# Hand-synchronised raw-engine kernel for a three-hop graph diffusion layer with residual and layer norm, pipelined across batches on all five engines

A Trainium2 kernel in raw Bass, reviewed for correctness before it was run.

## The reference

~~~python
import numpy as np
import jax
import jax.numpy as jnp
def _softmax(x, axis=-1):
    return jax.nn.softmax(x, axis=axis)
def _gelu(x):
    return jax.nn.gelu(x, approximate=True)
def _silu(x):
    return jax.nn.silu(x)
def _sigmoid(x):
    return jax.nn.sigmoid(x)
def _layernorm(x, axis=-1, eps=1e-05):
    m = jnp.mean(x, axis=axis, keepdims=True)
    v = jnp.var(x, axis=axis, keepdims=True)
    return (x - m) / jnp.sqrt(v + eps)
def _scatter_add(tgt, idx, src, axis=0):
    return tgt.at[idx].add(src)
def _segment_sum(src, seg, n):
    return jax.ops.segment_sum(src, seg, n)
kernel_name = 'mk_adj_resnorm_d1_adj_r2_c54ca4'
def setup_inputs(seed: int=0):
    np.random.seed(seed)
    _w = jnp.asarray
    def _rec_inputs():
        import jax
        import jax.numpy as jnp
        _gk = jax.random.key(seed)
        x = -0.0002928 + 1 * jax.random.normal(jax.random.fold_in(_gk, 1), (16, 512, 256), jnp.float32)
        _w = (1.0 + jnp.arange(512, dtype=jnp.float32)) ** (-0.5)
        _w = _w / _w.mean()
        _pij = jnp.clip(0.0078125 * _w[:, None] * _w[None, :], 0.0, 1.0)
        _a = jax.random.uniform(jax.random.fold_in(_gk, 2), (16, 512, 512)) < _pij
        _a = jnp.logical_or(_a, jnp.swapaxes(_a, -1, -2))
        _a = jnp.logical_or(_a, jnp.eye(512, dtype=bool))
        _af = _a.astype(jnp.float32)
        _af = _af * jax.random.uniform(jax.random.fold_in(_gk, 3), (16, 512, 512), jnp.float32, 0.05, 1)
        adj = _af
        return (x, adj)
    x, adj = _rec_inputs()
    def _L0_gnn_setup():
        import jax, jax.numpy as jnp
        import numpy as np
        B, N, DIN, DOUT, K = (4, 1024, 256, 256, 3)
        key = jax.random.key(seed)
        ks = jax.random.split(key, 8)
        X = jax.random.normal(ks[0], (B, N, DIN), dtype=jnp.float32)
        A = jax.random.uniform(ks[1], (B, N, N), dtype=jnp.float32)
        Wv = jax.random.normal(ks[2], (DIN, DOUT), dtype=jnp.float32) * 0.02
        bv = jax.random.normal(ks[3], (DOUT,), dtype=jnp.float32) * 0.02
        aw = jax.random.normal(ks[4], (2 * DOUT, 1), dtype=jnp.float32) * 0.05
        ab = jax.random.normal(ks[5], (1,), dtype=jnp.float32) * 0.05
        Wk = jax.random.normal(ks[6], (K, DIN, DOUT), dtype=jnp.float32) * 0.02
        bk = jax.random.normal(ks[7], (K, DOUT), dtype=jnp.float32) * 0.02
        return {'X': X, 'A': A, 'Wv': Wv, 'bv': bv, 'aw': aw, 'ab': ab, 'Wk': Wk, 'bk': bk}
    _L0_gnn_all = _L0_gnn_setup()
    _L0_gnn_in = {k: v for k, v in _L0_gnn_all.items() if k in ('Wv', 'bv', 'aw', 'ab', 'Wk', 'bk')}
    del _L0_gnn_all
    return {'x': x, 'adj': adj, 'L0_gnn_Wv': _L0_gnn_in['Wv'], 'L0_gnn_bv': _L0_gnn_in['bv'], 'L0_gnn_aw': _L0_gnn_in['aw'], 'L0_gnn_ab': _L0_gnn_in['ab'], 'L0_gnn_Wk': _L0_gnn_in['Wk'], 'L0_gnn_bk': _L0_gnn_in['bk']}
def reference(x, adj, L0_gnn_Wv, L0_gnn_bv, L0_gnn_aw, L0_gnn_ab, L0_gnn_Wk, L0_gnn_bk):
    import jax
    import jax.numpy as jnp
    def _L0_gnn_ref(X, A, Wv, bv, aw, ab, Wk, bk):
        import jax, jax.numpy as jnp
        import numpy as np
        B, N, DIN, DOUT, K = (4, 1024, 256, 256, 3)
        d = Wv.shape[1]
        Xw = X @ Wv + bv
        sj = Xw @ aw[:d, 0]
        si = Xw @ aw[d:, 0]
        e = jax.nn.leaky_relu(sj[:, None, :] + si[:, :, None] + ab[0], negative_slope=0.2)
        alpha_matrix = A * jnp.exp(e)
        transition = alpha_matrix / (jnp.sum(alpha_matrix, axis=-1, keepdims=True) + 1e-12)
        H = jnp.zeros(X.shape[:-1] + (d,), dtype=X.dtype)
        Xk = X
        for k in range(Wk.shape[0]):
            H = H + Xk @ Wk[k] + bk[k]
            Xk = jnp.einsum('bij,bjd->bid', transition, Xk)
        return jax.nn.relu(H)
    x = _layernorm(x + _L0_gnn_ref(x, adj, L0_gnn_Wv, L0_gnn_bv, L0_gnn_aw, L0_gnn_ab, L0_gnn_Wk, L0_gnn_bk), axis=-1)
    return x
_drawn_inputs = setup_inputs
def setup_inputs(seed=0):
    import zlib
    import numpy as np
    out = dict(_drawn_inputs(seed))
    spreads = {}
    factors = {'L0_gnn_Wv': 3.424, 'L0_gnn_bv': 21.532, 'L0_gnn_aw': 3.482}
    for name, (base, spread) in spreads.items():
        noise = np.random.default_rng([zlib.crc32(name.encode()), seed]).standard_normal(out[name].shape)
        drawn = base * np.exp(spread * noise) if base else spread * noise
        out[name] = jnp.asarray(drawn.astype(out[name].dtype))
    for name, factor in factors.items():
        out[name] = (out[name] * factor).astype(out[name].dtype)
    return out
~~~

## The kernel

A first version; none has passed the check yet.

The kernel computes the attention-weighted three-hop graph layer by Horner's rule, so that only two products with the transition matrix are needed, then adds the residual and layer-normalises. Matrix products run in float32r, with each operand split into a high and a low part to stay close to fp32 accuracy. The two attention dot products are folded into the weight matrix as extra columns, and the row sum comes from a column of ones. While batch b goes through its hops, the features and attention of batch b+1 and the transposes of batch b+2 are interleaved, ordered by counting semaphores inside per-engine loops.

~~~python
from collections import namedtuple
from contextlib import ExitStack
from concourse import mybir
ALU = mybir.AluOpType
ACT = mybir.ActivationFunctionType
F32 = mybir.dt.float32
F32R = mybir.dt.float32r
P = 128
SLOPE = 0.2
SUM_EPS = 1e-12
VAR_EPS = 1e-5
Batch = namedtuple("Batch", "at pair slot")
def batch(number):
    return Batch(number, number // 2, number % 2)
def in_loop(i, ahead):
    return Batch(2 * i + ahead, i + ahead // 2, ahead % 2)
def gnn_resnorm(nc, x, adj, Wv, bv, aw, ab, Wk, bk, out):
    B, N, D = x.shape
    HOPS = Wk.shape[0]
    NT = N // P
    DT = D // P
    WA = 2 * D
    WB = D + 2
    assert N == 4 * P and D == 2 * P and HOPS == 3 and B % 2 == 0
    with ExitStack() as ctx:
        def sb(name, shape, dt=F32):
            return ctx.enter_context(nc.sbuf_tensor(name, shape, dt))
        def psum(name, shape):
            return ctx.enter_context(nc.psum_tensor(name, shape, F32))
        def sem(name):
            return ctx.enter_context(nc.semaphore(name))
        hop_ps = psum("hop_ps", [P, 2, 512])
        feat_ps = psum("feat_ps", [P, 2, 512])
        adj_ps = psum("adj_ps", [P, 2, 512])
        xt_ps = psum("xt_ps", [P, 2, 512])
        ident = sb("ident", [P, P])
        minus_half = sb("minus_half", [P, NT])
        w_raw = sb("w_raw", [P, DT, WA + WB])
        w_high = sb("w_high", [P, DT, WA + WB], F32R)
        w_low = sb("w_low", [P, DT, WA + WB], F32R)
        wv_sb = sb("wv_sb", [P, DT, D])
        aw_row = sb("aw_row", [P, 2, D])
        bv_row = sb("bv_row", [P, D])
        bk_row = sb("bk_row", [P, HOPS, D])
        ab_col = sb("ab_col", [P, 1])
        scratch = sb("scratch", [P, D])
        dots = sb("dots", [P, 4])
        bias_row = sb("bias_row", [P, WB])
        x_in = sb("x_in", [P, 2, NT, D])
        x_res = sb("x_res", [P, 2, NT, D])
        a_in = sb("a_in", [P, 2, NT, N])
        xt_high = sb("xt_high", [P, DT, N], F32R)
        xt_low = sb("xt_low", [P, DT, N], F32R)
        xw0 = sb("xw0", [P, 2, NT, WB])
        xw1 = sb("xw1", [P, NT, D])
        g2_high = sb("g2_high", [P, NT, D + 2], F32R)
        g2_low = sb("g2_low", [P, NT, D], F32R)
        expo = sb("expo", [P, NT, N])
        alpha = sb("alpha", [P, NT, N])
        alpha_high = sb("alpha_high", [P, 2, NT, N], F32R)
        alpha_low = sb("alpha_low", [P, 2, NT, N], F32R)
        rowsum = sb("rowsum", [P, NT])
        inv_sum = sb("inv_sum", [P, NT])
        g1 = sb("g1", [P, NT, D])
        g1_high = sb("g1_high", [P, NT, D], F32R)
        g1_low = sb("g1_low", [P, NT, D], F32R)
        h = sb("h", [P, 2, D])
        y = sb("y", [P, 2, NT, D])
        stats = sb("stats", [P, NT, 6])
        moments = sb("moments", [P, 2, NT, 2])
        neg_mean = sb("neg_mean", [P, NT])
        variance = sb("variance", [P, NT])
        inv_std = sb("inv_std", [P, 2, NT])
        shift = sb("shift", [P, 2, NT])
        ident_zeroed = sem("ident_zeroed")
        ident_made = sem("ident_made")
        ones_made = sem("ones_made")
        wv_loaded = sem("wv_loaded")
        wk_loaded = sem("wk_loaded")
        rows_loaded = sem("rows_loaded")
        dots_made = sem("dots_made")
        w_folded = sem("w_folded")
        w_high_made = sem("w_high_made")
        w_split = sem("w_split")
        x_loaded = [sem(f"x_loaded{s}") for s in range(2)]
        a_loaded = [sem(f"a_loaded{s}") for s in range(2)]
        stored = [sem(f"stored{s}") for s in range(2)]
        xt_turned = sem("xt_turned")
        featB_done = sem("featB_done")
        featA_done = sem("featA_done")
        si_spread = sem("si_spread")
        adj_turned = sem("adj_turned")
        hop1_done = sem("hop1_done")
        hop2_done = sem("hop2_done")
        xt_high_made = sem("xt_high_made")
        g2_high_made = sem("g2_high_made")
        lrelu_done = sem("lrelu_done")
        expo_done = sem("expo_done")
        alpha_high_made = sem("alpha_high_made")
        g1_high_made = sem("g1_high_made")
        normalised = sem("normalised")
        xt_split = sem("xt_split")
        feat_out = [sem(f"feat_out{s}") for s in range(2)]
        hop_out = [sem(f"hop_out{s}") for s in range(2)]
        alpha_made = [sem(f"alpha_made{s}") for s in range(2)]
        rowsum_made = sem("rowsum_made")
        inv_sum_made = sem("inv_sum_made")
        y_made = sem("y_made")
        stats_made = sem("stats_made")
        moments_made = sem("moments_made")
        variance_made = sem("variance_made")
        inv_std_made = sem("inv_std_made")
        shift_made = sem("shift_made")
        res_kept = sem("res_kept")
        alpha_split = sem("alpha_split")
        g1_split = sem("g1_split")
        x_d = x.rearrange("b (t p) d -> b p t d", p=P)
        a_d = adj.rearrange("b (t p) j -> b p t j", p=P)
        out_d = out.rearrange("b (t p) d -> b p t d", p=P)
        wk_d = Wk.rearrange("k (t p) e -> k p t e", p=P)
        wv_d = Wv.rearrange("(t p) e -> p t e", p=P)
        block = ctx.enter_context(nc.Block())
        @block.sync
        def _(sp):
            def load_x(n):
                sp.dma_start(x_in[:, n.slot], x_d[n.at]).then_inc(x_loaded[n.slot], 16)
            def load_a(n):
                sp.dma_start(a_in[:, n.slot], a_d[n.at]).then_inc(a_loaded[n.slot], 16)
            def store(b):
                sp.wait_ge(normalised, 4 * (b.at + 1))
                sp.dma_start(out_d[b.at], y[:, b.slot]).then_inc(stored[b.slot], 16)
            load_x(batch(0))
            load_a(batch(0))
            load_x(batch(1))
            load_a(batch(1))
            with sp.Fori(0, B // 2 - 1) as i:
                for ahead in range(2):
                    b, m = in_loop(i, ahead), in_loop(i, ahead + 2)
                    sp.wait_ge(xt_turned, DT * (b.at + 1))
                    sp.wait_ge(res_kept, b.at + 1)
                    load_x(m)
                    sp.wait_ge(adj_turned, NT * (b.at + 1))
                    load_a(m)
                    store(b)
            store(batch(B - 2))
            store(batch(B - 1))
            for s in range(2):
                sp.wait_ge(stored[s], 16 * (B // 2))
        @block.tensor
        def _(pe):
            def turn_x(m, dt):
                if dt == 0:
                    pe.wait_ge(x_loaded[m.slot], 16 * (m.pair + 1))
                    pe.wait_ge(lrelu_done, NT * m.at)
                else:
                    pe.wait_ge(xt_split, DT * m.at)
                for t in range(NT):
                    mm = pe.transpose(xt_ps[:, dt, t * P:(t + 1) * P],
                                      x_in[:, m.slot, t, dt * P:(dt + 1) * P], ident[:, :])
                mm.then_inc(xt_turned, 1)
            def split_product(ps, c0, c1, t):
                for dt in range(DT):
                    xh = xt_high[:, dt, t * P:(t + 1) * P]
                    xl = xt_low[:, dt, t * P:(t + 1) * P]
                    pe.matmul(ps, xh, w_high[:, dt, c0:c1], start=(dt == 0), stop=False)
                    pe.matmul(ps, xh, w_low[:, dt, c0:c1], start=False, stop=False)
                    mm = pe.matmul(ps, xl, w_high[:, dt, c0:c1], start=False, stop=(dt == DT - 1))
                return mm
            def features_b(n, t):
                if t == 0:
                    pe.wait_ge(xt_split, DT * (n.at + 1))
                pe.wait_ge(feat_out[t % 2], 4 * n.at + t // 2)
                split_product(feat_ps[:, t % 2, 0:WB], WA, WA + WB, t).then_inc(featB_done, 1)
            def features_a(n, t):
                pe.wait_ge(feat_out[t % 2], 4 * n.at + 2 + t // 2)
                split_product(feat_ps[:, t % 2, 0:WA], 0, WA, t).then_inc(featA_done, 1)
            def spread_si(n):
                pe.wait_ge(feat_out[0], 4 * n.at + 2)
                pe.wait_ge(feat_out[1], 4 * n.at + 2)
                for t in range(NT):
                    mm = pe.transpose(xt_ps[:, 0, t * P:(t + 1) * P],
                                      xw0[:, n.slot, t, D + 1:D + 2].to_broadcast([P, P]), ident[:, :])
                mm.then_inc(si_spread, 1)
            def turn_adj(n, j):
                if j == 0:
                    pe.wait_ge(a_loaded[n.slot], 16 * (n.pair + 1))
                pe.wait_ge(alpha_made[j % 2], 2 * n.at + j // 2)
                for t in range(NT):
                    mm = pe.transpose(adj_ps[:, j % 2, t * P:(t + 1) * P],
                                      a_in[:, n.slot, t, j * P:(j + 1) * P], ident[:, :])
                mm.then_inc(adj_turned, 1)
            def hop1(b, t):
                if t == 0:
                    pe.wait_ge(alpha_split, NT * (b.at + 1))
                    pe.wait_ge(feat_out[0], 4 * (b.at + 1))
                    pe.wait_ge(feat_out[1], 4 * (b.at + 1))
                pe.wait_ge(hop_out[t % 2], 4 * b.at + t // 2)
                ps = hop_ps[:, t % 2, :]
                for j in range(NT):
                    ah = alpha_high[:, b.slot, j, t * P:(t + 1) * P]
                    al = alpha_low[:, b.slot, j, t * P:(t + 1) * P]
                    pe.matmul(ps[:, 0:D + 2], ah, g2_high[:, j, :], start=(j == 0), stop=False)
                    pe.matmul(ps[:, 0:D], ah, g2_low[:, j, :], start=False, stop=False)
                    mm = pe.matmul(ps[:, 0:D + 2], al, g2_high[:, j, :], start=False, stop=(j == NT - 1))
                mm.then_inc(hop1_done, 1)
            def hop2(b, t):
                if t == 0:
                    pe.wait_ge(g1_split, NT * (b.at + 1))
                pe.wait_ge(hop_out[t % 2], 4 * b.at + 2 + t // 2)
                ps = hop_ps[:, t % 2, 0:D]
                for j in range(NT):
                    ah = alpha_high[:, b.slot, j, t * P:(t + 1) * P]
                    al = alpha_low[:, b.slot, j, t * P:(t + 1) * P]
                    pe.matmul(ps, ah, g1_high[:, j, :], start=(j == 0), stop=False)
                    pe.matmul(ps, ah, g1_low[:, j, :], start=False, stop=False)
                    mm = pe.matmul(ps, al, g1_high[:, j, :], start=False, stop=(j == NT - 1))
                mm.then_inc(hop2_done, 1)
            def iteration(b, n=None, m=None):
                for t in range(NT):
                    hop1(b, t)
                    if n:
                        features_b(n, t)
                if n:
                    features_a(n, 0)
                    spread_si(n)
                    features_a(n, 1)
                    features_a(n, 2)
                    turn_adj(n, 0)
                    features_a(n, 3)
                    turn_adj(n, 1)
                hop2(b, 0)
                if n:
                    turn_adj(n, 2)
                hop2(b, 1)
                if n:
                    turn_adj(n, 3)
                if m:
                    turn_x(m, 0)
                hop2(b, 2)
                if m:
                    turn_x(m, 1)
                hop2(b, 3)
            pe.wait_ge(ident_made, 1)
            n = batch(0)
            turn_x(n, 0)
            turn_x(n, 1)
            pe.wait_ge(w_split, 1)
            for t in range(NT):
                features_b(n, t)
            features_a(n, 0)
            spread_si(n)
            for t in range(1, NT):
                features_a(n, t)
            for j in range(NT):
                turn_adj(n, j)
            turn_x(batch(1), 0)
            turn_x(batch(1), 1)
            pe.wait_ge(ones_made, 1)
            with pe.Fori(0, B // 2 - 1) as i:
                for ahead in range(2):
                    iteration(in_loop(i, ahead), in_loop(i, ahead + 1), in_loop(i, ahead + 2))
            iteration(batch(B - 2), batch(B - 1))
            iteration(batch(B - 1))
        @block.scalar
        def _(act):
            def high_x(m, dt):
                act.wait_ge(xt_turned, DT * m.at + dt + 1)
                act.copy(xt_high[:, dt, :], xt_ps[:, dt, :]).then_inc(xt_high_made, 1)
            def high_g2(n, t):
                act.wait_ge(featA_done, NT * n.at + t + 1)
                act.copy(g2_high[:, t, 0:D], feat_ps[:, t % 2, 0:D]).then_inc(g2_high_made, 1)
            def exponent(n, j):
                if j == 0:
                    act.wait_ge(si_spread, n.at + 1)
                    act.wait_ge(alpha_made[0], 2 * n.at)
                    act.wait_ge(alpha_made[1], 2 * n.at)
                act.activation(expo[:, j, :], xt_ps[:, 0, :], ACT.Prelu,
                               bias=xw0[:, n.slot, j, D:D + 1], alpha=SLOPE).then_inc(lrelu_done, 1)
                act.wait_ge(lrelu_done, NT * n.at + j + 1)
                act.activation(expo[:, j, :], expo[:, j, :], ACT.Exp).then_inc(expo_done, 1)
            def high_alpha(n, j):
                act.wait_ge(alpha_made[j % 2], 2 * n.at + j // 2 + 1)
                act.copy(alpha_high[:, n.slot, j, :], alpha[:, j, :]).then_inc(alpha_high_made, 1)
            def high_g1(b, t):
                if t == 0:
                    act.wait_ge(hop2_done, NT * b.at)
                act.wait_ge(hop_out[t % 2], 4 * b.at + t // 2 + 1)
                act.copy(g1_high[:, t, :], g1[:, t, :]).then_inc(g1_high_made, 1)
            def normalise(b):
                act.wait_ge(shift_made, b.at + 1)
                for t in range(NT):
                    act.activation(y[:, b.slot, t, :], y[:, b.slot, t, :], ACT.Identity,
                                   bias=shift[:, b.slot, t:t + 1],
                                   scale=inv_std[:, b.slot, t:t + 1]).then_inc(normalised, 1)
            def iteration(b, n=None, m=None):
                for t in range(NT):
                    high_g1(b, t)
                if n:
                    high_g2(n, 0)
                    exponent(n, 0)
                    high_g2(n, 1)
                    exponent(n, 1)
                    high_g2(n, 2)
                    exponent(n, 2)
                    high_alpha(n, 0)
                    high_g2(n, 3)
                    exponent(n, 3)
                    for j in range(1, NT):
                        high_alpha(n, j)
                if m:
                    high_x(m, 0)
                    high_x(m, 1)
                normalise(b)
            act.dma_start(wv_sb[:, :, :], wv_d).then_inc(wv_loaded, 16)
            act.dma_start(aw_row[:, :, :].rearrange("p m e -> p (m e)"),
                          aw.rearrange("e o -> (o e)").partition_broadcast(P)).then_inc(rows_loaded, 16)
            act.dma_start(bv_row[:, :], bv.partition_broadcast(P)).then_inc(rows_loaded, 16)
            act.dma_start(ab_col[:, :], ab.partition_broadcast(P)).then_inc(rows_loaded, 16)
            for c, k in enumerate((2, 1, 0)):
                act.dma_start(w_raw[:, :, c * D:(c + 1) * D], wk_d[k]).then_inc(wk_loaded, 16)
            act.dma_start(bk_row[:, :, :].rearrange("p k e -> p (k e)"),
                          bk.rearrange("k e -> (k e)").partition_broadcast(P)).then_inc(rows_loaded, 16)
            n = batch(0)
            high_x(n, 0)
            high_x(n, 1)
            act.wait_ge(w_folded, 1)
            act.copy(w_high[:, :, :], w_raw[:, :, :]).then_inc(w_high_made, 1)
            high_g2(n, 0)
            for j in range(NT):
                exponent(n, j)
                if j + 1 < NT:
                    high_g2(n, j + 1)
            for j in range(NT):
                high_alpha(n, j)
            high_x(batch(1), 0)
            high_x(batch(1), 1)
            with act.Fori(0, B // 2 - 1) as i:
                for ahead in range(2):
                    iteration(in_loop(i, ahead), in_loop(i, ahead + 1), in_loop(i, ahead + 2))
            iteration(batch(B - 2), batch(B - 1))
            iteration(batch(B - 1))
        @block.vector
        def _(dve):
            def low_x(m, dt):
                dve.wait_ge(xt_high_made, DT * m.at + dt + 1)
                dve.tensor_tensor(xt_low[:, dt, :], xt_ps[:, dt, :], xt_high[:, dt, :].bitcast(F32),
                                  ALU.subtract).then_inc(xt_split, 1)
            def keep_xw0(n, t):
                dve.wait_ge(featB_done, NT * n.at + t + 1)
                dve.tensor_tensor(xw0[:, n.slot, t, :], feat_ps[:, t % 2, 0:WB], bias_row[:, :],
                                  ALU.add).then_inc(feat_out[t % 2], 1)
            def split_g2(n, t):
                dve.wait_ge(featA_done, NT * n.at + t + 1)
                dve.tensor_copy(xw1[:, t, :], feat_ps[:, t % 2, D:2 * D])
                dve.wait_ge(g2_high_made, NT * n.at + t + 1)
                dve.tensor_tensor(g2_low[:, t, :], feat_ps[:, t % 2, 0:D], g2_high[:, t, 0:D].bitcast(F32),
                                  ALU.subtract).then_inc(feat_out[t % 2], 1)
            def make_alpha(n, j):
                if j == 0:
                    dve.wait_ge(alpha_split, NT * n.at)
                dve.wait_ge(adj_turned, NT * n.at + j + 1)
                dve.wait_ge(expo_done, NT * n.at + j + 1)
                dve.tensor_tensor(alpha[:, j, :], adj_ps[:, j % 2, :], expo[:, j, :],
                                  ALU.mult).then_inc(alpha_made[j % 2], 1)
            def leave_hop1(b, t):
                if t == 0:
                    dve.wait_ge(g1_split, NT * b.at)
                dve.wait_ge(hop1_done, NT * b.at + t + 1)
                dve.tensor_scalar(rowsum[:, t:t + 1], hop_ps[:, t % 2, D:D + 1], SUM_EPS, None,
                                  ALU.add).then_inc(rowsum_made, 1)
                dve.wait_ge(rowsum_made, NT * b.at + t + 1)
                dve.reciprocal(inv_sum[:, t:t + 1], rowsum[:, t:t + 1]).then_inc(inv_sum_made, 1)
                dve.wait_ge(inv_sum_made, NT * b.at + t + 1)
                dve.scalar_tensor_tensor(out=g1[:, t, :], in0=hop_ps[:, t % 2, 0:D],
                                         scalar=inv_sum[:, t:t + 1], in1=xw1[:, t, :],
                                         op0=ALU.mult, op1=ALU.add).then_inc(hop_out[t % 2], 1)
            def leave_hop2(b, t):
                dve.wait_ge(hop2_done, NT * b.at + t + 1)
                dve.scalar_tensor_tensor(out=h[:, t % 2, :], in0=hop_ps[:, t % 2, 0:D],
                                         scalar=inv_sum[:, t:t + 1], in1=xw0[:, b.slot, t, 0:D],
                                         op0=ALU.mult, op1=ALU.add).then_inc(hop_out[t % 2], 1)
            def add_residual(b, t):
                if t == 0:
                    dve.wait_ge(stored[b.slot], 16 * b.pair)
                    dve.wait_ge(res_kept, b.at + 1)
                dve.wait_ge(hop_out[t % 2], 4 * b.at + 2 + t // 2 + 1)
                dve.scalar_tensor_tensor(out=y[:, b.slot, t, :], in0=h[:, t % 2, :], scalar=0.0,
                                         in1=x_res[:, b.slot, t, :], op0=ALU.max,
                                         op1=ALU.add).then_inc(y_made, 1)
                dve.wait_ge(y_made, NT * b.at + t + 1)
                dve.bn_stats(stats[:, t, :], y[:, b.slot, t, :]).then_inc(stats_made, 1)
            def gather_moments(b):
                dve.wait_ge(stats_made, NT * (b.at + 1))
                for t in range(NT):
                    last = dve.bn_aggr(moments[:, b.slot, t, :], stats[:, t, :])
                last.then_inc(moments_made, 1)
            def iteration(b, n=None, m=None):
                for t in range(NT):
                    leave_hop1(b, t)
                    if n:
                        keep_xw0(n, t)
                if n:
                    split_g2(n, 0)
                    split_g2(n, 1)
                    split_g2(n, 2)
                    make_alpha(n, 0)
                    split_g2(n, 3)
                    make_alpha(n, 1)
                leave_hop2(b, 0)
                add_residual(b, 0)
                if n:
                    make_alpha(n, 2)
                leave_hop2(b, 1)
                add_residual(b, 1)
                if n:
                    make_alpha(n, 3)
                if m:
                    low_x(m, 0)
                leave_hop2(b, 2)
                add_residual(b, 2)
                if m:
                    low_x(m, 1)
                leave_hop2(b, 3)
                add_residual(b, 3)
                gather_moments(b)
            n = batch(0)
            dve.memset(bias_row[:, D + 1:D + 2], 0.0)
            dve.wait_ge(wv_loaded, 16)
            dve.wait_ge(rows_loaded, 4 * 16)
            made = 0
            for half in range(2):
                for dt in range(DT):
                    made += 1
                    dve.tensor_tensor_reduce(scratch[:, :], wv_sb[:, dt, :], aw_row[:, half, :], 1.0, 0.0,
                                             ALU.mult, ALU.add,
                                             w_raw[:, dt, WA + D + half:WA + D + half + 1]).then_inc(dots_made, 1)
                    dve.wait_ge(dots_made, made)
                made += 1
                dve.tensor_tensor_reduce(scratch[:, :], bv_row[:, :], aw_row[:, half, :], 1.0, 0.0,
                                         ALU.mult, ALU.add, dots[:, half:half + 1]).then_inc(dots_made, 1)
                dve.wait_ge(dots_made, made)
            dve.tensor_tensor(dots[:, 2:3], dots[:, 0:1], dots[:, 1:2], ALU.add).then_inc(dots_made, 1)
            dve.tensor_tensor(scratch[:, :], bk_row[:, 0, :], bk_row[:, 1, :], ALU.add).then_inc(dots_made, 1)
            dve.wait_ge(dots_made, made + 2)
            dve.tensor_tensor(bias_row[:, D:D + 1], dots[:, 2:3], ab_col[:, :], ALU.add)
            dve.wait_ge(wk_loaded, 3 * 16)
            dve.tensor_tensor(bias_row[:, 0:D], scratch[:, :], bk_row[:, 2, :], ALU.add).then_inc(w_folded, 1)
            dve.wait_ge(w_folded, 1)
            low_x(n, 0)
            low_x(n, 1)
            dve.wait_ge(w_high_made, 1)
            dve.tensor_tensor(w_low[:, :, :], w_raw[:, :, :], w_high[:, :, :].bitcast(F32),
                              ALU.subtract).then_inc(w_split, 1)
            for t in range(NT):
                keep_xw0(n, t)
            for t in range(NT):
                split_g2(n, t)
            for j in range(NT):
                make_alpha(n, j)
            low_x(batch(1), 0)
            low_x(batch(1), 1)
            with dve.Fori(0, B // 2 - 1) as i:
                for ahead in range(2):
                    iteration(in_loop(i, ahead), in_loop(i, ahead + 1), in_loop(i, ahead + 2))
            iteration(batch(B - 2), batch(B - 1))
            iteration(batch(B - 1))
        @block.gpsimd
        def _(pool):
            def low_g1(b, t):
                pool.wait_ge(g1_high_made, NT * b.at + t + 1)
                pool.tensor_tensor(g1_low[:, t, :], g1[:, t, :], g1_high[:, t, :].bitcast(F32),
                                   ALU.subtract).then_inc(g1_split, 1)
            def keep_residual(n):
                pool.wait_ge(x_loaded[n.slot], 16 * (n.pair + 1))
                pool.tensor_copy(x_res[:, n.slot], x_in[:, n.slot]).then_inc(res_kept, 1)
            def low_alpha(n, j):
                pool.wait_ge(alpha_high_made, NT * n.at + j + 1)
                pool.tensor_tensor(alpha_low[:, n.slot, j, :], alpha[:, j, :],
                                   alpha_high[:, n.slot, j, :].bitcast(F32),
                                   ALU.subtract).then_inc(alpha_split, 1)
            def norm_factors(b):
                pool.wait_ge(moments_made, b.at + 1)
                pool.tensor_scalar(neg_mean[:, :], moments[:, b.slot, :, 0], -1.0, None, ALU.mult)
                pool.tensor_scalar(variance[:, :], moments[:, b.slot, :, 1], VAR_EPS, None,
                                   ALU.add).then_inc(variance_made, 1)
                pool.wait_ge(variance_made, b.at + 1)
                pool.tensor_tensor(inv_std[:, b.slot, :], variance[:, :], minus_half[:, :],
                                   ALU.pow).then_inc(inv_std_made, 1)
                pool.wait_ge(inv_std_made, b.at + 1)
                pool.tensor_tensor(shift[:, b.slot, :], neg_mean[:, :], inv_std[:, b.slot, :],
                                   ALU.mult).then_inc(shift_made, 1)
            def iteration(b, n=None):
                for t in range(NT):
                    low_g1(b, t)
                if n:
                    pool.wait_ge(y_made, NT * b.at)
                    keep_residual(n)
                    for j in range(NT):
                        low_alpha(n, j)
                norm_factors(b)
            pool.memset(minus_half[:, :], -0.5)
            pool.memset(ident[:, :], 0.0).then_inc(ident_zeroed, 1)
            pool.wait_ge(ident_zeroed, 1)
            pool.affine_select(out=ident[:, :], in_=ident[:, :], compare_op=ALU.not_equal, fill=1.0,
                               base=0, pattern=[[-1, P]], channel_multiplier=1).then_inc(ident_made, 1)
            pool.memset(g2_high[:, :, D:D + 2].bitcast(F32), 1.0).then_inc(ones_made, 1)
            n = batch(0)
            keep_residual(n)
            for j in range(NT):
                low_alpha(n, j)
            with pool.Fori(0, B // 2 - 1) as i:
                for ahead in range(2):
                    iteration(in_loop(i, ahead), in_loop(i, ahead + 1))
            iteration(batch(B - 2), batch(B - 1))
            iteration(batch(B - 1))
_INS = ["x", "adj", "L0_gnn_Wv", "L0_gnn_bv", "L0_gnn_aw", "L0_gnn_ab", "L0_gnn_Wk", "L0_gnn_bk"]
def kernel(**inputs):
    import numpy as _np
    import concourse.bacc as _bacc
    from concourse import mybir as _mybir
    from concourse.bass_utils import run_bass_kernel_spmd as _run
    nc = _bacc.Bacc("TRN2", target_bir_lowering=False, num_devices=1)
    arrays, args = {}, []
    for name in _INS:
        a = _np.ascontiguousarray(inputs[name])
        arrays[f"in_{name}_dram"] = a
        args.append(nc.dram_tensor(f"in_{name}_dram", a.shape, _mybir.dt.from_np(a.dtype), kind="ExternalInput").ap())
    shape = arrays["in_x_dram"].shape
    args.append(nc.dram_tensor("out_0_dram", shape, _mybir.dt.float32, kind="ExternalOutput").ap())
    gnn_resnorm(nc, *args)
    r = _run(nc, [arrays], core_ids=[0])
    return r.results[0]["out_0_dram"]
~~~

## The check

The check is the build for the chip, then a run in the instruction-level simulator with its race detector on. The run must end, and the outputs must be finite and agree with the reference within bounds. The ways it can end:

A. it passes
B. a data race: two accesses to the same memory (SBUF, PSUM or DRAM) that nothing orders, a PSUM bank conflict among them
C. a semaphore race: a wait that different increments can meet, or an increment or clear that is not ordered with a wait and can change what the wait sees
D. deadlock or hang: instructions wait on each other for ever, whether the build finds the cycle, the simulator stops, or the run times out
E. NaN or inf turns up in an output or on the way
F. wrong values: finite, but they differ from the reference by more than the check allows
G. a read of memory that was never written or still holds another tile's data, or an access out of bounds
H. the build refuses the kernel: no space, an operand or instruction that the hardware rules do not allow, or a check of the builder such as low-precision accumulation
I. the chip stops the program with an error

## The review, before the run

**PSUM banks.** Four tensors of `[P, 2, 512]` fp32 fill exactly eight banks, so each middle index is one bank.
- `hop_ps`: PE writes and DVE reads. `hop_out[s]` rises four times per batch, matching waits `4b + t//2` and `4b + 2 + t//2`. Safe.
- `adj_ps`: PE writes and DVE reads, with two `alpha_made[s]` increments per batch. Safe.
- `xt_ps`: ACT copies, then DVE subtracts after `xt_high_made`. Bank 0 is reused for `spread_si` only after `xt_split`, and for the next x only after `lrelu_done >= NT * m.at`. Safe.
- `feat_ps`, first use: only DVE drains it in `keep_xw0`. Safe.
- `feat_ps`, second use: this is the doubtful place.
  - After `featA_done`, ACT runs `act.copy(g2_high[:, t, 0:D], feat_ps[:, t % 2, 0:D])`.
  - DVE waits for the same `featA_done` and runs `dve.tensor_copy(xw1[:, t, :], feat_ps[:, t % 2, D:2 * D])`.
  - `dve.wait_ge(g2_high_made, ...)` stands after that copy, so it orders only the later subtract.

The columns are disjoint, but 512 fp32 are one 2 KiB bank and both engines use all 128 partitions. The Trainium skill, "PSUM — Partial Sum Buffer", counts a ScalarE read against a VectorE read in one bank and quadrant as a collision, even at disjoint columns.

The overlap is real on the first trip. After `features_a(0, 0)`, ACT is already parked on `featA_done`. DVE has at most `keep_xw0(0, 3)` left before its copy. No semaphore separates the two, and the pattern repeats for every t of every batch. Moving the `g2_high_made` wait above the copy would close it.

**Counts and loops.** The loops cover b = 0..13 and the tails 14 and 15. `feat_out[s]` gains two from `keep_xw0` and two from `split_g2` per batch, matching waits `4n + t//2` and `4n + 2 + t//2`. Each compute semaphore has one incrementing engine. `rows_loaded` and `wk_loaded` are awaited only at full totals, 64 and 48. Input and output DMA semaphores are per slot with one transfer in flight.

**Deadlock.** Iteration b was walked on every engine. ACT's `high_alpha(n, 0)` needs `make_alpha(n, 0)`, which follows `split_g2(n, 2)`, whose `high_g2(n, 2)` ACT has already issued. `turn_x(m, 0)` needs x of b+2, which SP loads after `res_kept >= b + 1` from the Pool's previous iteration. No cycle was found.

**Buffer reuse.**
- `g2_high`, `g2_low` and `xw1` are single. They are rewritten after `featA_done`, which follows all of `hop1(b)` on PE; PE's `feat_out` waits before `features_a` cover DVE's own reads.
- `alpha_high`/`alpha_low`: the slot from b-1 is free because `high_g1(b, 0)` waits `hop2_done >= NT * b`.
- `x_in` needs `xt_turned` and `res_kept`; `x_res` needs `y_made`; `y` needs `stored`.
- `moments`, `neg_mean` and `shift` are ordered through the next batch's `g1_high_made` and `g1_split`.

**Same-engine reads.** `rowsum`, `inv_sum`, `h`, `y`, `expo`, `variance` and the folded columns each have a semaphore wait between write and read. Unmarked writes such as `neg_mean` precede a marked instruction on the same engine.

**Layout and numerics.** `alpha[j, i]` is already the stationary layout, and `sj` is the partition bias. Summed `bk` enters only the last term, matching the reference. Diagonal entries keep row sums positive, exponents stay far from overflow, and three split products are adequate. The ones columns are written before PE reads them.

**Space and build.** SBUF use is about 160 KiB per partition. No DVE instruction takes two PSUM tensors, and Pool touches none. Remaining build doubts are the fp32 view used to memset float32r ones, and the Pool `pow`.

The least trust belongs to `split_g2` beside `high_g2`. The main uncertainty is whether the detector counts two reads of one bank as a conflict.

A 27%, B 50%, C 3%, D 3%, E 1%, F 3%, G 2%, H 10%, I 1%

Forecast: B.

## The result

The version failed with a data race.

~~~text
PsumBankConflict: PSUM bank conflict (core 0): Activation READ(feat_ps) and the earlier DVE READ(feat_ps) both use PSUM bank 2, partitions 0-31, and nothing orders them: the earlier instruction is DVE instruction #25 and engine Activation is only synchronized with DVE instructions through #23. Two engines may not access one 2048-byte PSUM bank within the same 32-partition quadrant at the same time, reads included and whether or not their bytes overlap (here partitions 0-127 on DVE and 0-127 on Activation): the bank is one single-ported RAM per partition and the hardware does not arbitrate. On trn2 the NEFF runs to completion and NRT reports TRAINIUM_NC_ERROR_TYPE_PSUM_COLLISION (NRT_EXEC_COMPLETED_WITH_ERR, code 1004), a colliding read can return corrupted data and a colliding Activation or DVE write is mostly dropped; measured for every pairing of a PE write, an Activation read or write and a DVE read or write in one block, clean across quadrants and across banks. Order the two with a semaphore wait, or put them on different banks. (neuron-cc's scheduler fences such pairs, in a pass concourse does not run; Tile serializes the accesses to each PSUM bank.)
Prior Instruction I-1305 : DVE TensorCopy wait:S[featA_done]>=1 out=[dt.float32@xw1_set:[[1024, 128], [1, 256]]] in=[dt.float32@feat_ps_set+256:[[1024, 128], [1, 256]]] 
Current Instruction I-1016 : ACT TensorCopy wait:S[featA_done]>=1 out=[dt.float32r@g2_high_set:[[1032, 128], [1, 256]]] in=[dt.float32@feat_ps_set:[[1024, 128], [1, 256]]]  update:S[g2_high_made]++1
~~~

## The repair

A later version passed the same check. Against the failing version:

~~~diff
--- before.py
+++ after.py
@@ -20,7 +20,8 @@
     NT = N // P
     DT = D // P
     WA = 2 * D
-    WB = D + 2
+    WB = D + 4
+    SJ, SJ_REST, SI = D, D + 1, D + 2
     assert N == 4 * P and D == 2 * P and HOPS == 3 and B % 2 == 0
     with ExitStack() as ctx:
         def sb(name, shape, dt=F32):
@@ -35,6 +36,8 @@
         xt_ps = psum("xt_ps", [P, 2, 512])
         ident = sb("ident", [P, P])
         minus_half = sb("minus_half", [P, NT])
+        minus_one = sb("minus_one", [P, NT])
+        var_eps = sb("var_eps", [P, NT])
         w_raw = sb("w_raw", [P, DT, WA + WB])
         w_high = sb("w_high", [P, DT, WA + WB], F32R)
         w_low = sb("w_low", [P, DT, WA + WB], F32R)
@@ -55,6 +58,7 @@
         xw1 = sb("xw1", [P, NT, D])
         g2_high = sb("g2_high", [P, NT, D + 2], F32R)
         g2_low = sb("g2_low", [P, NT, D], F32R)
+        si_slope = sb("si_slope", [P, N])
         expo = sb("expo", [P, NT, N])
         alpha = sb("alpha", [P, NT, N])
         alpha_high = sb("alpha_high", [P, 2, NT, N], F32R)
@@ -94,7 +98,7 @@
         hop2_done = sem("hop2_done")
         xt_high_made = sem("xt_high_made")
         g2_high_made = sem("g2_high_made")
-        lrelu_done = sem("lrelu_done")
+        si_sloped = sem("si_sloped")
         expo_done = sem("expo_done")
         alpha_high_made = sem("alpha_high_made")
         g1_high_made = sem("g1_high_made")
@@ -103,6 +107,7 @@
         feat_out = [sem(f"feat_out{s}") for s in range(2)]
         hop_out = [sem(f"hop_out{s}") for s in range(2)]
         alpha_made = [sem(f"alpha_made{s}") for s in range(2)]
+        scores_made = sem("scores_made")
         rowsum_made = sem("rowsum_made")
         inv_sum_made = sem("inv_sum_made")
         y_made = sem("y_made")
@@ -151,7 +156,7 @@
             def turn_x(m, dt):
                 if dt == 0:
                     pe.wait_ge(x_loaded[m.slot], 16 * (m.pair + 1))
-                    pe.wait_ge(lrelu_done, NT * m.at)
+                    pe.wait_ge(scores_made, NT * m.at)
                 else:
                     pe.wait_ge(xt_split, DT * m.at)
                 for t in range(NT):
@@ -179,7 +184,7 @@
                 pe.wait_ge(feat_out[1], 4 * n.at + 2)
                 for t in range(NT):
                     mm = pe.transpose(xt_ps[:, 0, t * P:(t + 1) * P],
-                                      xw0[:, n.slot, t, D + 1:D + 2].to_broadcast([P, P]), ident[:, :])
+                                      xw0[:, n.slot, t, SI:SI + 1].to_broadcast([P, P]), ident[:, :])
                 mm.then_inc(si_spread, 1)
             def turn_adj(n, j):
                 if j == 0:
@@ -268,16 +273,15 @@
                 act.copy(xt_high[:, dt, :], xt_ps[:, dt, :]).then_inc(xt_high_made, 1)
             def high_g2(n, t):
                 act.wait_ge(featA_done, NT * n.at + t + 1)
-                act.copy(g2_high[:, t, 0:D], feat_ps[:, t % 2, 0:D]).then_inc(g2_high_made, 1)
-            def exponent(n, j):
-                if j == 0:
-                    act.wait_ge(si_spread, n.at + 1)
-                    act.wait_ge(alpha_made[0], 2 * n.at)
-                    act.wait_ge(alpha_made[1], 2 * n.at)
-                act.activation(expo[:, j, :], xt_ps[:, 0, :], ACT.Prelu,
-                               bias=xw0[:, n.slot, j, D:D + 1], alpha=SLOPE).then_inc(lrelu_done, 1)
-                act.wait_ge(lrelu_done, NT * n.at + j + 1)
-                act.activation(expo[:, j, :], expo[:, j, :], ACT.Exp).then_inc(expo_done, 1)
+                act.copy(g2_high[:, t, 0:D], feat_ps[:, t % 2, 0:D])
+                act.copy(xw1[:, t, :], feat_ps[:, t % 2, D:2 * D]).then_inc(g2_high_made, 1)
+            def slope_si(n):
+                act.wait_ge(si_spread, n.at + 1)
+                act.mul(si_slope[:, :], xt_ps[:, 0, :], SLOPE).then_inc(si_sloped, 1)
+            def exponential(n, j):
+                act.wait_ge(scores_made, NT * n.at + j + 1)
+                act.activation(expo[:, j, :], expo[:, j, :], ACT.Exp,
+                               bias=xw0[:, n.slot, j, SJ:SJ + 1]).then_inc(expo_done, 1)
             def high_alpha(n, j):
                 act.wait_ge(alpha_made[j % 2], 2 * n.at + j // 2 + 1)
                 act.copy(alpha_high[:, n.slot, j, :], alpha[:, j, :]).then_inc(alpha_high_made, 1)
@@ -297,16 +301,18 @@
                     high_g1(b, t)
                 if n:
                     high_g2(n, 0)
-                    exponent(n, 0)
+                    slope_si(n)
                     high_g2(n, 1)
-                    exponent(n, 1)
+                    exponential(n, 0)
                     high_g2(n, 2)
-                    exponent(n, 2)
+                    exponential(n, 1)
                     high_alpha(n, 0)
                     high_g2(n, 3)
-                    exponent(n, 3)
-                    for j in range(1, NT):
-                        high_alpha(n, j)
+                    exponential(n, 2)
+                    high_alpha(n, 1)
+                    exponential(n, 3)
+                    high_alpha(n, 2)
+                    high_alpha(n, 3)
                 if m:
                     high_x(m, 0)
                     high_x(m, 1)
@@ -326,10 +332,11 @@
             act.wait_ge(w_folded, 1)
             act.copy(w_high[:, :, :], w_raw[:, :, :]).then_inc(w_high_made, 1)
             high_g2(n, 0)
+            slope_si(n)
+            for t in range(1, NT):
+                high_g2(n, t)
             for j in range(NT):
-                exponent(n, j)
-                if j + 1 < NT:
-                    high_g2(n, j + 1)
+                exponential(n, j)
             for j in range(NT):
                 high_alpha(n, j)
             high_x(batch(1), 0)
@@ -349,12 +356,19 @@
                 dve.wait_ge(featB_done, NT * n.at + t + 1)
                 dve.tensor_tensor(xw0[:, n.slot, t, :], feat_ps[:, t % 2, 0:WB], bias_row[:, :],
                                   ALU.add).then_inc(feat_out[t % 2], 1)
-            def split_g2(n, t):
-                dve.wait_ge(featA_done, NT * n.at + t + 1)
-                dve.tensor_copy(xw1[:, t, :], feat_ps[:, t % 2, D:2 * D])
+            def low_g2(n, t):
                 dve.wait_ge(g2_high_made, NT * n.at + t + 1)
                 dve.tensor_tensor(g2_low[:, t, :], feat_ps[:, t % 2, 0:D], g2_high[:, t, 0:D].bitcast(F32),
                                   ALU.subtract).then_inc(feat_out[t % 2], 1)
+            def score(n, j):
+                if j == 0:
+                    dve.wait_ge(si_sloped, n.at + 1)
+                    dve.wait_ge(alpha_made[0], 2 * n.at)
+                    dve.wait_ge(alpha_made[1], 2 * n.at)
+                dve.scalar_tensor_tensor(out=expo[:, j, :], in0=si_slope[:, :],
+                                         scalar=xw0[:, n.slot, j, SJ_REST:SJ_REST + 1],
+                                         in1=xt_ps[:, 0, :], op0=ALU.add,
+                                         op1=ALU.max).then_inc(scores_made, 1)
             def make_alpha(n, j):
                 if j == 0:
                     dve.wait_ge(alpha_split, NT * n.at)
@@ -390,7 +404,6 @@
                 dve.wait_ge(y_made, NT * b.at + t + 1)
                 dve.bn_stats(stats[:, t, :], y[:, b.slot, t, :]).then_inc(stats_made, 1)
             def gather_moments(b):
-                dve.wait_ge(stats_made, NT * (b.at + 1))
                 for t in range(NT):
                     last = dve.bn_aggr(moments[:, b.slot, t, :], stats[:, t, :])
                 last.then_inc(moments_made, 1)
@@ -400,11 +413,15 @@
                     if n:
                         keep_xw0(n, t)
                 if n:
-                    split_g2(n, 0)
-                    split_g2(n, 1)
-                    split_g2(n, 2)
+                    low_g2(n, 0)
+                    score(n, 0)
+                    score(n, 1)
+                    low_g2(n, 1)
+                    score(n, 2)
+                    score(n, 3)
+                    low_g2(n, 2)
                     make_alpha(n, 0)
-                    split_g2(n, 3)
+                    low_g2(n, 3)
                     make_alpha(n, 1)
                 leave_hop2(b, 0)
                 add_residual(b, 0)
@@ -418,31 +435,37 @@
                     low_x(m, 0)
                 leave_hop2(b, 2)
                 add_residual(b, 2)
+                leave_hop2(b, 3)
+                add_residual(b, 3)
+                dve.wait_ge(stats_made, NT * (b.at + 1))
                 if m:
                     low_x(m, 1)
-                leave_hop2(b, 3)
-                add_residual(b, 3)
                 gather_moments(b)
             n = batch(0)
-            dve.memset(bias_row[:, D + 1:D + 2], 0.0)
+            dve.memset(bias_row[:, SI:WB], 0.0)
+            dve.memset(w_raw[:, :, WA + SI + 1:WA + WB], 0.0)
             dve.wait_ge(wv_loaded, 16)
             dve.wait_ge(rows_loaded, 4 * 16)
             made = 0
-            for half in range(2):
+            for half, column in enumerate((WA + SJ, WA + SI)):
                 for dt in range(DT):
                     made += 1
                     dve.tensor_tensor_reduce(scratch[:, :], wv_sb[:, dt, :], aw_row[:, half, :], 1.0, 0.0,
                                              ALU.mult, ALU.add,
-                                             w_raw[:, dt, WA + D + half:WA + D + half + 1]).then_inc(dots_made, 1)
+                                             w_raw[:, dt, column:column + 1]).then_inc(dots_made, 1)
                     dve.wait_ge(dots_made, made)
                 made += 1
                 dve.tensor_tensor_reduce(scratch[:, :], bv_row[:, :], aw_row[:, half, :], 1.0, 0.0,
                                          ALU.mult, ALU.add, dots[:, half:half + 1]).then_inc(dots_made, 1)
                 dve.wait_ge(dots_made, made)
+            dve.tensor_scalar(w_raw[:, :, WA + SJ_REST], w_raw[:, :, WA + SJ], SLOPE - 1.0, None, ALU.mult)
+            dve.tensor_tensor(scratch[:, :], bk_row[:, 0, :], bk_row[:, 1, :], ALU.add).then_inc(dots_made, 1)
             dve.tensor_tensor(dots[:, 2:3], dots[:, 0:1], dots[:, 1:2], ALU.add).then_inc(dots_made, 1)
-            dve.tensor_tensor(scratch[:, :], bk_row[:, 0, :], bk_row[:, 1, :], ALU.add).then_inc(dots_made, 1)
             dve.wait_ge(dots_made, made + 2)
-            dve.tensor_tensor(bias_row[:, D:D + 1], dots[:, 2:3], ab_col[:, :], ALU.add)
+            dve.tensor_tensor(bias_row[:, SJ:SJ + 1], dots[:, 2:3], ab_col[:, :], ALU.add).then_inc(dots_made, 1)
+            dve.wait_ge(dots_made, made + 3)
+            dve.tensor_scalar(bias_row[:, SJ_REST:SJ_REST + 1], bias_row[:, SJ:SJ + 1], SLOPE - 1.0, None,
+                              ALU.mult)
             dve.wait_ge(wk_loaded, 3 * 16)
             dve.tensor_tensor(bias_row[:, 0:D], scratch[:, :], bk_row[:, 2, :], ALU.add).then_inc(w_folded, 1)
             dve.wait_ge(w_folded, 1)
@@ -453,8 +476,11 @@
                               ALU.subtract).then_inc(w_split, 1)
             for t in range(NT):
                 keep_xw0(n, t)
-            for t in range(NT):
-                split_g2(n, t)
+            low_g2(n, 0)
+            for j in range(NT):
+                score(n, j)
+            for t in range(1, NT):
+                low_g2(n, t)
             for j in range(NT):
                 make_alpha(n, j)
             low_x(batch(1), 0)
@@ -471,7 +497,6 @@
                 pool.tensor_tensor(g1_low[:, t, :], g1[:, t, :], g1_high[:, t, :].bitcast(F32),
                                    ALU.subtract).then_inc(g1_split, 1)
             def keep_residual(n):
-                pool.wait_ge(x_loaded[n.slot], 16 * (n.pair + 1))
                 pool.tensor_copy(x_res[:, n.slot], x_in[:, n.slot]).then_inc(res_kept, 1)
             def low_alpha(n, j):
                 pool.wait_ge(alpha_high_made, NT * n.at + j + 1)
@@ -480,8 +505,8 @@
                                    ALU.subtract).then_inc(alpha_split, 1)
             def norm_factors(b):
                 pool.wait_ge(moments_made, b.at + 1)
-                pool.tensor_scalar(neg_mean[:, :], moments[:, b.slot, :, 0], -1.0, None, ALU.mult)
-                pool.tensor_scalar(variance[:, :], moments[:, b.slot, :, 1], VAR_EPS, None,
+                pool.tensor_tensor(neg_mean[:, :], moments[:, b.slot, :, 0], minus_one[:, :], ALU.mult)
+                pool.tensor_tensor(variance[:, :], moments[:, b.slot, :, 1], var_eps[:, :],
                                    ALU.add).then_inc(variance_made, 1)
                 pool.wait_ge(variance_made, b.at + 1)
                 pool.tensor_tensor(inv_std[:, b.slot, :], variance[:, :], minus_half[:, :],
@@ -490,21 +515,26 @@
                 pool.tensor_tensor(shift[:, b.slot, :], neg_mean[:, :], inv_std[:, b.slot, :],
                                    ALU.mult).then_inc(shift_made, 1)
             def iteration(b, n=None):
+                if n:
+                    pool.wait_ge(x_loaded[n.slot], 16 * (n.pair + 1))
+                    pool.wait_ge(y_made, NT * b.at)
                 for t in range(NT):
                     low_g1(b, t)
                 if n:
-                    pool.wait_ge(y_made, NT * b.at)
                     keep_residual(n)
                     for j in range(NT):
                         low_alpha(n, j)
                 norm_factors(b)
             pool.memset(minus_half[:, :], -0.5)
+            pool.memset(minus_one[:, :], -1.0)
+            pool.memset(var_eps[:, :], VAR_EPS)
             pool.memset(ident[:, :], 0.0).then_inc(ident_zeroed, 1)
             pool.wait_ge(ident_zeroed, 1)
             pool.affine_select(out=ident[:, :], in_=ident[:, :], compare_op=ALU.not_equal, fill=1.0,
                                base=0, pattern=[[-1, P]], channel_multiplier=1).then_inc(ident_made, 1)
             pool.memset(g2_high[:, :, D:D + 2].bitcast(F32), 1.0).then_inc(ones_made, 1)
             n = batch(0)
+            pool.wait_ge(x_loaded[0], 16)
             keep_residual(n)
             for j in range(NT):
                 low_alpha(n, j)
~~~

## Which parts matter

Each of these was run through the same check:

- the repair without its part at lines 483 to 508 (from `pool.tensor_scalar(neg_mean[:, :], moments[:, b.slot, :, 0], -1.0, Non`) of the failing version: read memory that it had not written, or went out of bounds ("RuntimeError: Attempt to read data for sbuf tensor x_in (id: 21) accessed memory that's uninitialized")

## Why

**The fault.** `high_g2` on ScalarE and `split_g2` on VectorE read the same PSUM bank after the same wait, and nothing orders the two reads.

`hop_ps` has two banks, so `feat_ps[:, 0, :]` is bank 2. `features_a` fills all 512 fp32 columns of it and increments `featA_done`. Two engines are released by that increment:

- ScalarE: `act.copy(g2_high[:, t, 0:D], feat_ps[:, t % 2, 0:D])`
- VectorE: `dve.tensor_copy(xw1[:, t, :], feat_ps[:, t % 2, D:2 * D])`

The columns are disjoint. The halves, 256 × 4 = 1024 bytes each, still lie in one 2048-byte bank and cover all 128 partitions. The wait `dve.wait_ge(g2_high_made, NT * n.at + t + 1)` stands after VectorE's copy, so it orders only the later subtract.

**How the message arises.** Both printed instructions wait for `S[featA_done]>=1`, which is `NT * 0 + 0 + 1`: batch 0, t = 0, before the loop. ScalarE's latest knowledge of VectorE comes through PE. `features_a(0, 0)` waits `feat_out[0] >= 2`, and the second increment of that semaphore is `keep_xw0(0, 2)`. After it VectorE still has `keep_xw0(0, 3)` and then the `xw1` copy. That fits the tool's "through #23" against "DVE instruction #25", although the tool does not name #23.

By reading, no later t or batch is ordered either. Each `high_g2` comes before any ScalarE wait that depends on the matching `xw1` copy, and each `xw1` copy before any VectorE wait that depends on the matching `high_g2`. The tool reported only the first pair.

**What removes it.** In the repair ScalarE makes both copies, and the increment sits on the second: `act.copy(xw1[:, t, :], feat_ps[:, t % 2, D:2 * D]).then_inc(g2_high_made, 1)`. `low_g2` has lost the VectorE copy and reads the bank only after `g2_high_made`. PE refills the bank only after the subtract increments `feat_out`. This is a cure: every pair of engines on the bank is now ordered.

**What does not bear on the message.** None of the following touches the conflicting `feat_ps` reads:

- the replacement of Prelu by `slope_si`, `score` and `exponential`, with the wider `WB` and its new columns;
- the moved `stats_made` wait and `low_x(m, 1)`;
- the Pool constants `minus_one` and `var_eps`.

The new `score` reads `xt_ps` bank 0 on VectorE, and `si_sloped` orders it after ScalarE's read. That guard is needed by the rewrite; in the failing version VectorE read that bank only in `low_x`, after `xt_high_made`.

**The run of a part.** Without lines 483 to 508 the repair fails on uninitialised `x_in`. The repair deletes the `x_loaded` wait inside `keep_residual` and puts its replacements, `pool.wait_ge(x_loaded[0], 16)` and one in `iteration`, inside that part. The run shows that the moved wait is needed. It says nothing about the bank conflict, since the failing version had the wait in place.

**Smaller repair, not run.** Moving the `g2_high_made` wait above VectorE's `tensor_copy` would order the two reads. The evidence does not settle whether the failing version would then pass, because the other changes were not tried one by one. Nor does it show why Prelu and the Pool `tensor_scalar` calls were replaced.

## On a chip

It is to be expected when the two copies overlap in time. The Trainium skill, "PSUM — Partial Sum Buffer", reports that a ScalarE read against a VectorE read in one bank and quadrant raised `PSUM_COLLISION` on 20 of 20 executes of a test built to overlap them, disjoint columns included, with colliding readers mostly getting wrong data. The tool message names the same error, with code 1004, and says that a colliding read can return corrupted data; no chip run of this kernel is shown.

## The review in hindsight

The review was right in both the place and the letter. The deciding step was to treat `feat_ps` by bank instead of by column, and to look at where the ordering wait stands: "`dve.wait_ge(g2_high_made, ...)` stands after that copy, so it orders only the later subtract."

It then placed VectorE relative to the waiting ScalarE on the first trip: "DVE has at most `keep_xw0(0, 3)` left before its copy." That agrees with the tool's gap between #23 and #25, and with the batch 0, t = 0 pair that the tool printed.

It left 27% for a pass and named as its main uncertainty whether the detector counts two reads of one bank. The code could not answer that; the result does. The fix it offered, moving the wait, is not the one taken and was not run.

## What to carry to other kernels

When one matmul result is drained by two engines, check order by PSUM bank and 32-partition quadrant. Disjoint columns, and both accesses being reads, do not make it safe.
Two engines that wait for the same producer semaphore are not ordered with each other by that wait. Check that the wait joining them stands before the first access to the bank, not only before the access that uses the other engine's data.
When a wait is moved out of a helper, check that every caller is still ordered by it: the run without one part of this repair read `x_in` before it was loaded.
